# A change to a kernel

A Trainium2 kernel in raw Bass. Each change is traced through the code before it is run; then its result is given, and at the end why.

## The inputs

The reference program's inputs, by name, type and shape:

~~~text
x: float32 [32, 64, 256]
ctx_1024: float32 [32, 1601, 256]
L0_xattn_Wq: float32 [256, 256]
L0_xattn_Wk: float32 [256, 256]
L0_xattn_Wv: float32 [256, 256]
L0_attn_Wq: float32 [256, 64]
L0_attn_Wk: float32 [256, 64]
L0_attn_Wv: float32 [256, 256]
L0_ffn_w1: float32 [1024, 256]
L0_ffn_conv_w: float32 [1024, 1, 3]
L0_ffn_conv_b: float32 [1024]
L0_ffn_w2: float32 [256, 1024]
L1_xattn_W_kv: float32 [256, 512]
L1_xattn_W_q: float32 [256, 256]
L1_xattn_W_proj: float32 [256, 256]
L1_xattn_b_proj: float32 [256]
L1_attn_Wq: float32 [16, 16, 16]
L1_attn_Wk: float32 [16, 16, 16]
L1_attn_Wv: float32 [16, 16, 16]
L1_attn_W_O: float32 [256, 256]
L1_ffn_router_w: float32 [8, 256]
L1_ffn_gate_w: float32 [8, 1024, 256]
L1_ffn_up_w: float32 [8, 1024, 256]
L1_ffn_down_w: float32 [8, 256, 1024]
~~~

## The kernel

This version passes the check below. Parts that the changes do not touch are left out, as marked.

~~~python
from contextlib import ExitStack
import concourse.bass as bass
from concourse import mybir
ALU = mybir.AluOpType
ACT = mybir.ActivationFunctionType
F32 = mybir.dt.float32
F32R = mybir.dt.float32r
I32 = mybir.dt.int32
BF16 = mybir.dt.bfloat16
AX = mybir.AxisListType.X
P = 128
B, S, D = 32, 64, 256
NK = 1601
NKP = NK + 1
TILES = B * S // P
KT = D // P
KEY_TILES = -(-NK // P)
LAST_KEYS = NK - (KEY_TILES - 1) * P
HEADS, HD = 16, 16
PAIRS = HEADS // 2
HPT = P // HD
HID = 1024
HT = HID // P
EXPERTS = 8
CHUNK = 512
CHUNKS = B * S // CHUNK
TPC = CHUNK // P
BPC = CHUNK // S
UJ = HT // 2
UW = 2 * KT * UJ * P + UJ * D
UP_GATE = 2 * KT * UJ * P
SLOT_TILE = 256
SUBS = SLOT_TILE // P
SLOT_TILES = (2 * B * S - EXPERTS) // SLOT_TILE + EXPERTS
UNITS = 2 * SLOT_TILES
ROW = D + 4
RAWS = 3
TOKEN_BUFS = 3
VW = HD + 1
EPS = 1e-5
MASKED = -1e30
# ... lines 42 to 55 stand in the diff
HPQ = HEADS // QUARTERS
WEIGHTS = dict(sq=64, sk=64, sv=D, cq=D, hq=P, hk=P, hv=P, router=EXPERTS)
A_WEIGHTS = ("sq", "sk", "sv")
def at_head(h):
    return (2 * (h // 4 % 2) + h // 8) * 4 * S + h % 4 * S
def keys_of(t):
    return P if t < KEY_TILES - 1 else LAST_KEYS
class Tally:
    def __init__(self, **per):
        self.base, self.done, self.trip, self.per = 0, 0, None, per
        self.rate = 0
    def up(self, n=1):
        self.done += n
        return self.now()
    def now(self, less=0):
        fixed = self.base + self.done - less
        return fixed if self.trip is None else self.trip * self.rate + fixed
    def enter(self, phase, trip, first=0):
        self.rate = self.per.get(phase, 0)
        self.base, self.done, self.trip = self.base + self.done - first * self.rate, 0, trip
    def leave(self, phase, trips, first=0):
        assert self.done == self.rate, (phase, self.done, self.rate)
        self.base, self.done, self.trip = self.base + (first + trips) * self.rate, 0, None
def build(nc, io, out):
    ctx = ExitStack()
    with ctx:
        def sb(name, shape, dt=F32):
            return ctx.enter_context(nc.sbuf_tensor(name, shape, dt))
        def sem(name):
            return ctx.enter_context(nc.semaphore(name))
        x = sb("x", [P, TILES, D])
        ident = sb("ident", [P, P])
# ... lines 88 to 97 left out
        w = {n: sb("w_" + n, [P, KT, width]) for n, width in WEIGHTS.items() if n not in A_WEIGHTS}
# ... lines 99 to 105 left out
        cat = sb("cat", [P, D])
        attn_ch = sb("attn_ch", [P, KT, P])
        shift = sb("shift", [P, HEADS * S // 2], BF16)
        m8 = sb("m8", [P, 4, 32])
# ... lines 110 to 131 left out
        inc_et = sb_m("inc_et", [P, EXPERTS, TILES])
        place = sb_m("place", [P, TILES, EXPERTS])
        mask = sb_m("mask", [P, TILES, EXPERTS])
        slot_f = sb_m("slot_f", [P, 2, TILES])
        slot_i = sb_m("slot_i", [P, 2, TILES], I32)
        tile_no = sb_m("tile_no", [P, SLOT_TILES])
        past = sb_m("past", [P, EXPERTS + 1, SLOT_TILES])
        chosen = sb_m("chosen", [P, EXPERTS, SLOT_TILES])
        expert_f = sb_m("expert_f", [P, SLOT_TILES])
        expert_u = sb_m("expert_u", [P, SLOT_TILES], I32)
        tile_gate = sb_m("tile_gate", [P, SLOT_TILES])
        spans = sb_m("spans", [P, 3 * EXPERTS])
        rt = sb_m("rt", [P, 5 * TILES * EXPERTS])
        rsmall = sb_m("rsmall", [P, 56])
        moments_m = sb_m("moments_m", [P, TILES, 6])
        mv_m = sb_m("mv_m", [P, TILES, 2])
        rstd_m = sb_m("rstd_m", [P, 2, TILES])
        xnT_m = [sb_m(f"xnT_m{n}", [P, KT, P]) for n in range(TPC)]
        phase_m.close()
        phase_b, sb_b = scope()
        ctx_raw = sb_b("ctx_raw", [P, NKP])
        ctx_hi = sb_b("ctx_hi", [P, KT, NKP], F32R)
        ctx_lo = sb_b("ctx_lo", [P, KT, NKP], F32R)
        vals = sb_b("vals", [P, 2, KEY_TILES * HEADS * VW + HD])
        k_hi = sb_b("k_hi", [P, 2, KT, NKP], F32R)
        k_lo = sb_b("k_lo", [P, 2, KT, NKP], F32R)
        probs = sb_b("probs", [P, PROBS, HEADS * S])
        qbd_hi = sb_b("qbd_hi", [P, 2, KT, HPT * S], F32R)
        qbd_lo = sb_b("qbd_lo", [P, 2, KT, HPT * S], F32R)
        q_hi = sb_b("q_hi", [P, KT, P], F32R)
        q_lo = sb_b("q_lo", [P, KT, P])
# ... lines 163 to 169 stand in the diff
        attn4 = sb_b("attn4", [P, 4, P])
        phase_b.close()
        ctxT = sb("ctxT", [P, 2, KT * NKP])
        ctxN = sb("ctxN", [P, 2, KEY_TILES, D])
        work = sb("work", [P, 2, KT * NKP])
        hq_buf = sb("hq_buf", [P, 2048])
        identb = sb("identb", [P, P], BF16)
        big = sb("big", [P, 4096])
        w_a = {n: sb("w_" + n, [P, KT, width]) for n, width in WEIGHTS.items() if n in A_WEIGHTS}
        w.update(w_a)
        fold = sb("fold", [P, KT, D])
        vout = sb("vout", [P, KT, D])
        convw = sb("convw", [P, HT, 3])
        convb = sb("convb", [P, HT])
        w1q = sb("w1q", [P, KT, HID], BF16)
        w2q = sb("w2q", [P, HT, D], BF16)
        stat_s = sb("stat_s", [P, 6])
        mv_s = sb("mv_s", [P, 2])
        rstd_s = sb("rstd_s", [P, 2])
        moments_f = sb("moments_f", [P, TPC, 6])
        mv_f = sb("mv_f", [P, TPC, 2])
        rstd_f = sb("rstd_f", [P, 2, TPC])
        PS = ctx.enter_context(nc.psum_tensor("PS", [P, 8 * 512], F32))
        slots_d = nc.dram_tensor("slots_d", (SLOT_TILES * SLOT_TILE, ROW), F32).ap()
        sum_d = nc.dram_tensor("sum_d", (B * S + SLOT_TILE, D), F32).ap()
        def bank(n, width=512, rows=slice(0, P), at=0):
            return PS[rows, 512 * n + at:512 * n + at + width]
        ctxTv = ctxT[:, :, :].rearrange("p b (k n) -> p b k n", k=KT)
        ctxNf = ctxN[:, :, :, :].rearrange("p b t n -> p (b t n)")
        probsA = big[:, 0:NK]
        probsAT = big[:, 1664:1664 + KEY_TILES * P].rearrange("p (t q) -> p t q", q=P)
        qkT = big[:, 3328:3584].rearrange("p (k t) -> p k t", k=KT)
        att = cat[:, :]
# ... lines 203 to 229 left out
        def vals_of(n, t):
            all_of = vals[:, n, 0:KEY_TILES * HEADS * VW].rearrange("p (t h d) -> p t h d", h=HEADS, d=VW)
# ... lines 232 to 240 left out
        S_ = {n: sem(n) for n in """
# ... lines 242 to 244 left out
            qk_ps qk_ready scores_ps nmax_ready probsA_ready pT_ps pT_ready av_ps att_ready attT_ps attT_ready outA_ps x_done
# ... lines 246 to 248 left out
            wkv_hi_ready wkv_lo_ready ctx_hi_ready ctx_lo_ready proj_ps k_raw_ready k_hi_ready k_lo_ready v_ready mx_ps mx_red m8_ready m8T_ps shift_ready
            qB_ps qB_ready q_hi_ready q_lo_ready qbd_hi_ready qbd_lo_ready sc_ps pr_ready pv_done sums_ready den_ps cp_zero cp_in ones_ready attn_ready
            po_ps sqkv_ps sqkv_ready skbd_ready s4_ps s4_masked p4_ready p4T_ps p4T_ready o4_ps cat_ready wo_ps
# ... lines 252 to 275 left out
        def _(sp):
# ... lines 277 to 293 left out
            for h in range(HEADS):
                g, j = divmod(h, 4)
                sp.dma_start(w_cp4[32 * j:32 * j + HD, g, :], io["w_cp"][h % HPT * HD:h % HPT * HD + HD, h // HPT, :]).then_inc(s.cp_in, 16)
            for a in range(KT):
                if a:
                    sp.wait_ge(s.ctx_lo_ready, a * CTX_PARTS)
                sp.dma_start(ctx_raw[:, :], io["ctxT"][0, :, a * NKP:(a + 1) * NKP]).then_inc(s.ctxB_in, 16)
                if not a:
                    sp.wait_ge(s.x_done, XDONE_F)
                    sp.dma_start(wkv_raw, io["w_kv"]).then_inc(s.wkv_in, 16)
            sp.wait_ge(s.ids_ready, 4)
            for k in range(SUBS):
                sp.dma_start(slots_d.rearrange("(i s p) c -> s p i c", s=SUBS, p=P)[k],
                             pad_rows[:, k, None, :].broadcast_to([P, SLOT_TILES, ROW])).then_inc(s.pads_in, 16)
            with sp.Fori(1, B) as n:
                for a in range(KT):
                    sp.wait_ge(s.ctx_lo_ready, n * (KT * CTX_PARTS) + a * CTX_PARTS)
                    sp.dma_start(ctx_raw[:, :], io["ctxT"][bass.ds(n, 1), :, a * NKP:(a + 1) * NKP].rearrange("b p n -> (b p) n"))\
                      .then_inc(s.ctxB_in, 16)
            sp.wait_ge(s.x_done, XDONE_B)
# ... lines 314 to 343 left out
        def _(g):
# ... lines 345 to 354 left out
            g.memset(m8[:, :, :], 0.0).then_inc(s.consts_ready, 1)
# ... lines 356 to 388 left out
            def rsqrt_tiles(mv, rstd, tiles):
                g.wait_ge(s.ln_var, var.up(tiles))
                g.tensor_tensor(rstd[:, 0, :], mv[:, :, 1], eps[:, 0:1].broadcast_to([P, tiles]), ALU.add).then_inc(s.pool_step, 1)
                g.wait_ge(s.pool_step, step.up())
                g.tensor_tensor(rstd[:, 1, :], rstd[:, 0, :], neghalf[:, 0:1].broadcast_to([P, tiles]), ALU.pow).then_inc(s.ln_rstd, 1)
# ... lines 394 to 409 left out
            rows = Tally(F=2)
            with g.Fori(0, CHUNKS) as c:
                enter("F", c)
                hsc.enter("F", c)
                rows.enter("F", c)
# ... lines 415 to 422 left out
                g.wait_ge(s.rows_ready, rows.up(2))
# ... lines 424 to 429 left out
            scp = Tally(B=2 * KEY_TILES)
# ... lines 431 to 433 left out
            def split_keys(n):
                for p, (_, a, chunk) in enumerate(K_PIECES):
                    c, width = PROJ_CHUNKS[chunk]
                    g.wait_ge(s.k_hi_ready, kp.up())
                    g.tensor_tensor(k_lo[:, n, a, c:c + width], k_raw[p % 2][:, 0:width], k_hi[:, n, a, c:c + width].bitcast(F32),
                                    ALU.subtract).then_inc(s.k_lo_ready, 1)
            def split_ctx(part):
                a, half = divmod(part, CTX_PARTS)
                cols = slice(half * (NKP // CTX_PARTS), (half + 1) * (NKP // CTX_PARTS))
                g.wait_ge(s.ctx_hi_ready, ctp.up())
                g.tensor_tensor(ctx_lo[:, a, cols], ctx_raw[:, cols], ctx_hi[:, a, cols].bitcast(F32), ALU.subtract).then_inc(s.ctx_lo_ready, 1)
            def spread_queries(b):
                for to, part, done in ((qbd_hi, q_hi[:, :, :].bitcast(F32), s.qbd_hi_ready), (qbd_lo, q_lo[:, :, :], s.qbd_lo_ready)):
                    g.tensor_tensor(to[:, b, :, :].rearrange("p a (h q) -> p a h q", h=HPT),
                                    part[:, :, None, b * S:b * S + S].broadcast_to([P, KT, HPT, S]),
                                    head_of[:, None, :, None].broadcast_to([P, KT, HPT, S]), ALU.mult).then_inc(done, 1)
            def split_queries():
# ... lines 451 to 453 left out
                g.wait_ge(s.q_lo_ready, qb.now())
            def spread_keys(q):
                a, h = divmod(q * HPQ, HPT)
                if q >= 2:
                    g.wait_ge(s.s4_ps, s4p.up())
                g.tensor_tensor(skbd[q % 2], skT[:, a, None, :].broadcast_to([P, HPQ, P]),
                                head_of[:, h:h + HPQ, None].broadcast_to([P, HPQ, P]), ALU.mult).then_inc(s.skbd_ready, 1)
            def pool_pair(first, last):
                if not first:
                    g.wait_ge(s.sc_ps, scp.now())
# ... lines 464 to 480 left out
                if not last:
# ... lines 482 to 488 left out
                    g.wait_ge(s.sc_ps, scp.now() + KEY_TILES)
                    spread_queries(0)
                scp.up(2 * KEY_TILES)
# ... lines 492 to 495 left out
            for part in range(KT * CTX_PARTS):
                split_ctx(part)
            split_keys(0)
            for part in range(KT * CTX_PARTS):
                split_ctx(part)
# ... lines 501 to 543 left out
        def _(act):
            names = dict(xn_ps=dict(A=1, B=2, M=TPC), xs_ps=dict(A=1), qk_ps=dict(A=1), nmax=dict(A=1), attT=dict(A=1), qkv=dict(A=1),
                         snmax=dict(A=1), spT=dict(A=1),
                         xqT=dict(F=TPC), rows=dict(F=2), conv=dict(F=HT),
                         proj=dict(B=2 * len(PIECES)), sc=dict(B=2 * KEY_TILES), pv=dict(B=2),
# ... lines 549 to 572 left out
            def copy_qkv():
                act.wait_ge(s.qkv_ps, T["qkv"].up())
                act.copy(qk_s, bank(1, 256, slice(0, 64), 256)).then_inc(s.qkv_ready, 1)
# ... lines 576 to 583 left out
            def act_pair_a(first, last):
# ... lines 585 to 587 left out
                act.activation(probsA, PS[:, 2048:2048 + NK], ACT.Exp, bias=small[:, 1:2], scale=1 / 16,
# ... lines 589 to 612 left out
            with act.Fori(0, CHUNKS) as c:
# ... lines 614 to 618 left out
                act.wait_ge(s.rows_ps, T["rows"].up())
# ... lines 620 to 623 left out
                act.wait_ge(s.rows_ps, T["rows"].up())
                act.copy(rowscale, bank(5)).then_inc(s.rows_ready, 1)
            leave("F", CHUNKS)
            def evac(piece, n):
# ... lines 628 to 631 left out
                if kind == "k":
                    c, width = PROJ_CHUNKS[b]
                    p = pieces_evac[0] - 1
                    if p >= 2:
                        act.wait_ge(s.k_lo_ready, T["k_lo"].now() + p - 1)
                    act.copy(k_raw[p % 2][:, 0:width], bank(at, width)).then_inc(s.k_raw_ready, 1)
                    act.copy(k_hi[:, n, a, c:c + width], bank(at, width)).then_inc(s.k_hi_ready, 1)
                elif b - a == 2:
                    act.copy(vals_of(n, slice(a, b))[:, :, :, 0:HD], bank(at).rearrange("p (t h d) -> p t h d", h=HEADS, d=HD)).then_inc(s.v_ready, 1)
                else:
                    act.copy(vals_of(n, a)[0:LAST_KEYS, :, 0:HD], bank(at, D, slice(0, LAST_KEYS)).rearrange("p (h d) -> p h d", d=HD)).then_inc(s.v_ready, 1)
            def round_ctx(part):
                a, half = divmod(part, CTX_PARTS)
                cols = slice(half * (NKP // CTX_PARTS), (half + 1) * (NKP // CTX_PARTS))
                if half == 0:
# ... lines 647 to 677 left out
            def act_pair(first, last):
                for b in range(2):
# ... lines 680 to 688 left out
                    for t in range(KEY_TILES):
                        g = b * KEY_TILES + t
                        rows = slice(0, keys_of(t))
                        act.wait_ge(s.sc_ps, T["sc"].up())
                        act.activation(probs[rows, t % PROBS, :], PS[rows, 1024 * (t % 2):1024 * (t % 2) + 1024],
# ... lines 694 to 709 left out
            for part in range(KT * CTX_PARTS):
                round_ctx(part)
# ... lines 712 to 715 left out
            for part in range(KT * CTX_PARTS):
                round_ctx(part)
# ... lines 718 to 751 left out
            def round_hidden(m):
                u, pair = divmod(m, 2)
# ... lines 754 to 756 left out
                act.copy(h_hi[u % 2][:, 2 * pair:2 * pair + 2, :], hidden[m % 2][:, :, :]).then_inc(s.h_hi_ready, 1)
# ... lines 758 to 774 left out
        def _(pe):
            names = dict(xn=dict(A=1, B=2, M=TPC), xnT=dict(A=1, B=2, M=TPC), xs=dict(A=1), xsT=dict(A=1), qk=dict(A=1), probsA=dict(A=1), pT=dict(A=4),
                         att=dict(A=1), attT=dict(A=1), qkv=dict(A=2), sp=dict(A=1), spT=dict(A=1),
                         xq=dict(F=TPC), xqT=dict(F=TPC), diag=dict(F=2), h_scaled=dict(F=HT), hmax=dict(F=1), hq=dict(F=HT),
                         k_sb=dict(B=2 * len(K_PIECES)), v_sb=dict(B=2 * len(V_PIECES)), mx=dict(B=2 * MAX_UNITS), m8=dict(B=2), shift=dict(B=8),
                         qbd=dict(B=2), pr=dict(B=2 * KEY_TILES),
                         attn=dict(B=2), sums=dict(B=2), sqkv=dict(B=3), skbd=dict(B=QUARTERS), s4_masked=dict(B=QUARTERS), p4=dict(B=QUARTERS * HPQ), p4T=dict(B=QUARTERS),
                         cat=dict(B=QUARTERS), x_done=dict(A=2, F=TPC, B=3),
# ... lines 783 to 817 left out
            def project_s():
                pe.wait_ge(s.xsT_ready, T["xsT"].up())
                for n, m in enumerate(("sq", "sk")):
                    for k in range(KT):
                        pe.matmul(bank(1, P, slice(0, 64), 256 + n * P), w[m][:, k, :], xsT[:, k, :], start=k == 0, stop=k == KT - 1)
# ... lines 823 to 831 left out
            def weigh_s():
                pe.wait_ge(s.spT_ready, T["spT"].up())
                pe.matmul(bank(2, D, at=256), pT_s, v_s, start=True, stop=True).then_inc(s.so_ps, 1)
                T["x_done"].up()
            def pe_pair_a(first, last):
                pe.wait_ge(s.qk_ready, T["qk"].up())
                pe.wait_ge(s.ctxT_in, T["ctx"].up(16))
                for n, (c, width) in enumerate(KEY_CHUNKS):
                    for k in range(KT):
                        for b in range(2):
                            mm = pe.matmul(bank(4 + n, width, slice(b * S, b * S + S)), qkT[:, k, b * S:b * S + S],
                                           ctxTv[:, b, k, c:c + width], start=k == 0, stop=k == KT - 1)
# ... lines 844 to 848 left out
                for t in range(KEY_TILES):
                    to = (5, 6, 7, 0)[t // 4]
                    mm = pe.transpose(bank(to, P, slice(0, keys_of(t)), (t % 4) * P), probsA[:, t * P:t * P + keys_of(t)], ident[:, :])
                    if t % 4 == 3 or t == KEY_TILES - 1:
# ... lines 853 to 855 left out
                pe.wait_ge(s.ctxN_in, T["ctx"].now())
                for t in range(KEY_TILES):
                    if t % 4 == 0:
                        pe.wait_ge(s.pT_ready, T["pT"].up())
                    rows = slice(0, keys_of(t))
                    for b in range(2):
                        mm = pe.matmul(bank(4, D, slice(b * S, b * S + S)), probsAT[rows, t, b * S:b * S + S], ctxN[rows, b, t, :],
                                       start=t == 0, stop=t == KEY_TILES - 1)
# ... lines 864 to 880 left out
                T["x_done"].up()
# ... lines 882 to 897 left out
            with pe.Fori(0, CHUNKS) as c:
# ... lines 899 to 927 left out
                for k in range(TPC):
                    if k >= 2:
                        pe.wait_ge(s.x_done, T["x_done"].up())
                    for j in range(HT):
                        mm = pe.matmul(bank(6 + k % 2, D), hq[:, j, k * P:k * P + P], w2q[:, j, :], start=j == 0, stop=j == HT - 1)
                    mm.then_inc(s.o_ps, 1)
                T["x_done"].up(2)
            leave("F", CHUNKS)
            count = [0]
            def project(piece, n):
                kind, a, b = piece
                at = 6 - count[0] % 2
                count[0] += 1
                p = count[0] - 1
                if p >= 2 and p - 2 < len(K_PIECES):
                    pe.wait_ge(s.k_hi_ready, T["k_sb"].now() + p - 1)
                elif p >= 2:
                    pe.wait_ge(s.v_ready, T["v_sb"].now() + p - 1 - len(K_PIECES))
                if kind == "k":
                    c, width = PROJ_CHUNKS[b]
                    cols = slice(a * P, a * P + P)
                    for k in range(KT):
                        pe.matmul(bank(at, width), wkv_hi[:, k, cols], ctx_hi[:, k, c:c + width], start=k == 0, stop=False)
                        pe.matmul(bank(at, width), wkv_hi[:, k, cols], ctx_lo[:, k, c:c + width], start=False, stop=False)
                        mm = pe.matmul(bank(at, width), wkv_lo[:, k, cols], ctx_hi[:, k, c:c + width], start=False, stop=k == KT - 1)
                else:
                    for t in range(a, b):
                        rows = slice(0, keys_of(t))
                        keys = slice(t * P, t * P + keys_of(t))
                        to = bank(at, D, rows, (t - a) * D)
                        for k in range(KT):
                            pe.matmul(to, ctx_hi[:, k, keys], wkv_hi[:, k, D:2 * D], start=k == 0, stop=False)
                            pe.matmul(to, ctx_hi[:, k, keys], wkv_lo[:, k, D:2 * D], start=False, stop=False)
# ... lines 961 to 974 stand in the diff
                pe.wait_ge(s.pr_ready, T["pr"].up())
                for g in range(4):
                    for j in range(4):
                        h = 4 * g + j
                        mine = (t * HEADS + h) * VW
                        mm = pe.matmul(bank(4, S, slice(32 * j, 32 * j + 32), g * S), vals[rows, n, mine:mine + 32],
                                       probs[rows, t % PROBS, at_head(h):at_head(h) + S],
                                       start=t == 0 and g == 0, stop=t == KEY_TILES - 1, skip_group_check=True)
                if t == KEY_TILES - 1:
                    mm.then_inc(s.pv_done, 1)
            def end_batch(n, fin):
                pe.wait_ge(s.sums_ready, T["sums"].up())
                if n == 0 and fin:
                    pe.wait_ge(s.p4T_ready, T["p4T"].now() + 1)
                pe.matmul(bank(7, D), spread[:, :, :].rearrange("p j d -> p (j d)"), sums_sb[:, :], start=True, stop=True).then_inc(s.den_ps, 1)
            def finish(g):
                if g == 0:
                    pe.wait_ge(s.attn_ready, T["attn"].up(2))
                    pe.wait_ge(s.cp_in, 16 * HEADS)
                    for k in range(4):
                        mm = pe.matmul(bank(7, D), attn4[:, k, :], w_cp4[:, k, :], start=k == 0, stop=k == 3)
                    mm.then_inc(s.po_ps, 1)
                if g == 2:
                    transpose_xn(7)
                if g == 3:
                    pe.wait_ge(s.v_ready, T["v_sb"].now())
                    pe.wait_ge(s.xnT_ready, T["xnT"].up())
                    for n, m in enumerate(("hq", "hk")):
                        for a in range(KT):
                            pe.matmul(bank(7, P, at=(2 * n + a) * P), w[m][:, a, :], xnT[:, a, :], start=True, stop=True)
                    for a in range(KT):
                        mm = pe.matmul(bank(6, P, at=a * P), xnT[:, a, :], w["hv"][:, a, :], start=True, stop=True)
                    mm.then_inc(s.sqkv_ps, 1)
                if g in (4, 6, 8, 10):
                    q = (g - 4) // 2
                    if q == 0:
                        pe.wait_ge(s.k_lo_ready, T["k_sb"].now())
# ... lines 1012 to 1023 left out
                if g in (7, 9, 11, 13):
                    q = (g - 7) // 2
                    if q:
                        pe.wait_ge(s.cat_ready, T["cat"].up())
                    if q in (0, 3):
                        pe.wait_ge(s.v_ready, T["v_sb"].now())
                    pe.wait_ge(s.p4T_ready, T["p4T"].up())
                    for k in range(HPQ):
                        mm = pe.matmul(bank(5, HD, at=k * HD), p4T[:, k, :], v4[:, (q * HPQ + k) * HD:(q * HPQ + k + 1) * HD], start=True, stop=True)
                    mm.then_inc(s.o4_ps, 1)
                if g == 15:
                    T["s4_masked"].up()
                    pe.wait_ge(s.cat_ready, T["cat"].up())
                    pe.matmul(bank(7, 1), ones[:, :], ones[:, 0:1], start=True, stop=True)
                    catv = cat[:, :].rearrange("p (i r) -> p r i", r=4)
                    for r in range(4):
                        for b in range(2):
                            rows = slice(b * S, b * S + S)
                            mm = pe.matmul(bank(5 + b, D, rows), catv[rows, r, :], wo[rows, r, :], start=r == 0, stop=r == 3)
                    mm.then_inc(s.wo_ps, 1)
                    T["x_done"].up(3)
            def prepare(g):
                if g == 19:
                    transpose_xn(7)
                if g == 20:
                    pe.wait_ge(s.xnT_ready, T["xnT"].up())
                    for o in range(KT):
                        for k in range(KT):
                            mm = pe.matmul(bank(7, P, at=o * P), w["cq"][:, k, o * P:o * P + P], xnT[:, k, :], start=k == 0, stop=k == KT - 1)
                    mm.then_inc(s.qB_ps, 1)
            def pe_batch(n, first, last):
                ahead = not (last and n == 1)
                pieces = list(PIECES) if ahead else []
                count[0] = 0
                pe.wait_ge(s.k_lo_ready, T["k_sb"].now())
                pe.wait_ge(s.qbd_hi_ready, T["qbd"].up())
# ... lines 1060 to 1077 stand in the diff
                for piece in pieces:
                    project(piece, 1 - n)
                if ahead:
                    T["k_sb"].up(len(K_PIECES))
                    T["v_sb"].up(len(V_PIECES))
                pe.wait_ge(s.shift_ready, T["shift"].up(4))
                for t in range(KEY_TILES):
                    rows = slice(0, keys_of(t))
                    keys = slice(t * P, t * P + keys_of(t))
                    halves = [(r, slice(64 * r, 64 * r + 64)) for r in range(2)]
                    for r, part in halves:
                        pe.matmul(bank(2 * (t % 2) + r, 512, rows), onesb[part, rows], shift[part, :], start=True, stop=False, skip_group_check=True)
                    for a in range(KT):
                        for keys_part, queries in ((k_hi, qbd_hi), (k_hi, qbd_lo), (k_lo, qbd_hi)):
                            for r, part in halves:
                                mm = pe.matmul(bank(2 * (t % 2) + r, 256, rows, a * 256), keys_part[part, n, a, keys],
                                               queries[part, n, a, r * 256:r * 256 + 256], start=False, stop=keys_part is k_lo, skip_group_check=True)
                    mm.then_inc(s.sc_ps, 1)
                    if t >= 1:
                        weigh(n, t - 1)
                    if not first:
                        finish(n * KEY_TILES + t)
                    if not last:
                        prepare(n * KEY_TILES + t)
            def pe_pair(first, last):
                for n in range(2):
                    pe_batch(n, first, last)
            pe.wait_ge(s.x_done, XDONE_F)
            prepare(19)
            prepare(20)
            count[0] = 0
            pe.wait_ge(s.wkv_lo_ready, 1)
            pe.wait_ge(s.ctx_lo_ready, T["ctxB"].up(KT * CTX_PARTS))
            for piece in PIECES:
                project(piece, 0)
# ... lines 1113 to 1120 left out
            weigh(1, KEY_TILES - 1)
            end_batch(1, True)
# ... lines 1123 to 1148 left out
            def up_and_gate(u):
                gate_hi, up_hi, _ = unit_parts(unit_hi[u % 2])
                gate_lo, up_lo, _ = unit_parts(unit_lo[u % 2])
# ... lines 1152 to 1155 left out
                for pair in range(2):
                    m = 2 * u + pair
                    if m >= 2:
                        pe.wait_ge(s.hidden_ready, m - 1)
                    for at, hi, lo, done in ((m % 2, gate_hi, gate_lo, s.g_ps), (2 + m % 2, up_hi, up_lo, s.u_ps)):
                        for j in range(2):
                            to = bank(at, SLOT_TILE, at=j * SLOT_TILE)
                            for k in range(KT):
                                cols = slice((2 * pair + j) * P, (2 * pair + j) * P + P)
# ... lines 1165 to 1168 left out
            def down(u):
                _, _, out_hi = unit_parts(unit_hi[u % 2])
                _, _, out_lo = unit_parts(unit_lo[u % 2])
                i, half = divmod(u, 2)
                pe.wait_ge(s.h_lo_ready, 2 * (u + 1))
                pe.wait_ge(s.down_lo, u + 1)
                for n in range(SUBS):
                    if not half and i:
                        pe.wait_ge(s.eo_ready, (i - 1) * SUBS + n + 1)
                    cols = slice(n * P, n * P + P)
                    for j in range(UJ):
                        pe.matmul(bank(4 + n, D), h_hi[u % 2][:, j, cols], out_hi[:, j, :], start=j == 0 and half == 0, stop=False)
                        pe.matmul(bank(4 + n, D), h_hi[u % 2][:, j, cols], out_lo[:, j, :], start=False, stop=False)
                        mm = pe.matmul(bank(4 + n, D), h_lo[u % 2][:, j, cols], out_hi[:, j, :], start=False, stop=j == UJ - 1 and half == 1)
# ... lines 1183 to 1192 left out
        def _(v):
            names = dict(step=dict(A=7, F=43, B=21),
                         rstd=dict(A=2, F=1, B=2), scores=dict(A=1), pT=dict(A=4), probsA=dict(A=1), av=dict(A=1), outA=dict(A=1),
                         ss=dict(A=1), sp=dict(A=1), so=dict(A=1), x_done=dict(A=2, F=TPC, B=3),
                         rows=dict(F=2), h_ps=dict(F=HT), mid=dict(F=HT), silu=dict(F=HT), hmaxT=dict(F=1), o=dict(F=TPC), odd=dict(F=HT // 2),
                         mx=dict(B=2 * MAX_UNITS), m8T=dict(B=2), den=dict(B=2),
# ... lines 1199 to 1243 left out
            for n, r in enumerate((w1_raw, w2_raw)):
                v.tensor_reduce(small[:, 86 + n:87 + n], r, AX, ALU.add, apply_absolute_value=True).then_inc(s.vec_step, 1)
# ... lines 1246 to 1262 left out
            def norm_s(xi):
                v.wait_ge(s.x_done, T["x_done"].now())
# ... lines 1265 to 1267 left out
            def mask_s():
# ... lines 1269 to 1271 left out
                v.tensor_reduce(small[:, 4:5], s_s, AX, ALU.max).then_inc(s.vec_step, 1)
                v.wait_ge(s.vec_step, own())
                v.tensor_scalar(small[:, 5:6], small[:, 4:5], -1 / 8, None, ALU.mult).then_inc(s.snmax_ready, 1)
            def add_s(xi):
# ... lines 1276 to 1279 left out
                v.scalar_tensor_tensor(xi, bank(2, D, at=256), small[:, 7:8], xi, ALU.mult, ALU.add).then_inc(s.x_done, 1)
                T["x_done"].up()
            def vec_pair_a(before, xi, after):
# ... lines 1283 to 1285 left out
                v.tensor_reduce(small[:, 0:1], PS[:, 2048:2048 + NK], AX, ALU.max).then_inc(s.vec_step, 1)
# ... lines 1287 to 1290 left out
                for q in range(4):
# ... lines 1292 to 1294 left out
                    else:
                        v.tensor_copy(probsAT[0:LAST_KEYS, 12, :], bank(0, P, slice(0, LAST_KEYS))).then_inc(s.pT_ready, 1)
# ... lines 1297 to 1306 left out
                v.tensor_tensor(xi, bank(3, D, at=256), xi, ALU.add).then_inc(s.x_done, 1)
                T["x_done"].up()
# ... lines 1309 to 1318 left out
            v.wait_ge(s.x_done, XDONE_A)
# ... lines 1320 to 1322 left out
            with v.Fori(0, CHUNKS) as c:
# ... lines 1324 to 1329 left out
                for k in range(TPC):
                    v.wait_ge(s.vec_step, own())
                    v.tensor_reduce(small[:, k:k + 1], xn_f[k], AX, ALU.max, apply_absolute_value=True).then_inc(s.vec_step, 1)
# ... lines 1333 to 1347 left out
                v.wait_ge(s.rows_ready, T["rows"].up())
# ... lines 1349 to 1356 left out
                v.tensor_reduce(hmax, hs.rearrange("p j t -> p t j"), AX, ALU.max, apply_absolute_value=True).then_inc(s.hmax_ready, 1)
                v.wait_ge(s.hmaxT_ps, T["hmaxT"].up())
                v.tensor_reduce(small[:, 16:20], bank(4).rearrange("p (k t) -> p k t", k=TPC), AX, ALU.max).then_inc(s.vec_step, 1)
                v.wait_ge(s.vec_step, own())
                v.tensor_scalar(small[:, 20:24], small[:, 16:20], 1e-5, None, ALU.max).then_inc(s.vec_step, 1)
                v.wait_ge(s.vec_step, own())
                v.reciprocal(small[:, 24:28], small[:, 20:24]).then_inc(s.vec_step, 1)
                v.wait_ge(s.vec_step, own())
                v.tensor_scalar(small[:, 28:32], small[:, 24:28], 127.0, None, ALU.mult).then_inc(s.vec_step, 1)
                v.tensor_scalar(small[:, 32:36], small[:, 20:24], small[:, 85:86], None, ALU.mult).then_inc(s.vec_step, 1)
                v.wait_ge(s.vec_step, T["step"].up(2))
                diagonals(28)
                v.wait_ge(s.rows_ready, T["rows"].up())
                for j in range(HT):
                    if j % 2:
                        v.wait_ge(s.odd_scaled, T["odd"].up())
                    else:
                        v.tensor_tensor(hs[:, j, :], hs[:, j, :], rowscale, ALU.mult).then_inc(s.vec_step, 1)
                        v.wait_ge(s.vec_step, own())
                    v.tensor_scalar(hq[:, j, :], hs[:, j, :], MAGIC, MAGIC, ALU.add, ALU.subtract).then_inc(s.hq_ready, 1)
                for k in range(TPC):
                    xk = x[:, bass.ds(c * TPC + k, 1), :].rearrange("p a n -> p (a n)")
                    v.wait_ge(s.o_ps, T["o"].up())
                    v.scalar_tensor_tensor(xk, bank(6 + k % 2, D), small[:, 32 + k:33 + k], xk, ALU.mult, ALU.add).then_inc(s.x_done, 1)
                T["x_done"].up(TPC)
                v.wait_ge(s.x_done, T["x_done"].now())
            leave("F", CHUNKS)
            def end_batch(b):
                v.wait_ge(s.den_ps, T["den"].up())
                v.reciprocal(inv_sb[:, :], bank(7, D)).then_inc(s.vec_step, 1)
                v.wait_ge(s.vec_step, own())
                v.tensor_tensor(attn4[:, :, b * S:b * S + S], sums_sb[:, :].rearrange("p (g q) -> p g q", g=4),
# ... lines 1389 to 1403 stand in the diff
                v.scalar_tensor_tensor(sh8[:, 1, :], bank(2, P), -1.0, sh8[:, 0, :], ALU.mult, ALU.subtract)\
                 .then_inc(s.vec_step, 1)
                v.wait_ge(s.vec_step, own())
                for r in range(2):
                    for part in range(2):
                        rows = slice(64 * r + 32 * part, 64 * r + 32 * part + PAIRS)
                        for a in range(KT):
                            mine = slice(rows.start + 4 * a + 2 * r, rows.start + 4 * a + 2 * r + 2)
                            ins = v.tensor_tensor(shift[rows, a * 256:a * 256 + 256].rearrange("p (h q) -> p h q", h=2),
                                                  sh8[rows, part, None, :].broadcast_to([PAIRS, 2, P]),
                                                  ident[rows, mine, None].broadcast_to([PAIRS, 2, P]), ALU.mult)
                        ins.then_inc(s.shift_ready, 1)
            def finish(g, xi):
                if g == 0:
                    v.wait_ge(s.po_ps, T["po"].up())
                    v.tensor_tensor(xi, bank(7, D), xi, ALU.add).then_inc(s.vec_step, 1)
                    v.wait_ge(s.vec_step, own())
                    v.tensor_tensor(xi, xi, bias_p[:, :], ALU.add).then_inc(s.x_done, 1)
                    v.wait_ge(s.x_done, T["x_done"].up())
                    v.tensor_copy(carrier_v[:, :], eps[:, :])
                    moments(xi)
                if g == 1:
                    normalize(xi).then_inc(s.xn_ready, 1)
                if g in (4, 6, 8, 10):
                    q = (g - 4) // 2
                    if q >= 2:
                        v.wait_ge(s.p4T_ps, T["p4T"].up())
                    v.wait_ge(s.s4_ps, T["s4"].up())
                    v.tensor_tensor(s4[q % 2], bank(6).rearrange("p (h t) -> p h t", h=HPQ),
                                    causal[:, None, :].broadcast_to([P, HPQ, P]), ALU.add).then_inc(s.vec_step, 1)
                    v.wait_ge(s.vec_step, own())
                    v.tensor_reduce(s4_max, s4[q % 2], AX, ALU.max).then_inc(s.vec_step, 1)
                    v.wait_ge(s.vec_step, own())
                    v.tensor_scalar(s4_nmax[q % 2], s4_max, -(HD ** -0.5), None, ALU.mult).then_inc(s.s4_masked, 1)
                if g in (7, 9, 11, 13):
# ... lines 1439 to 1443 left out
                    v.tensor_tensor(cat[:, q * HPQ * HD:(q + 1) * HPQ * HD].rearrange("p (h e) -> p h e", h=HPQ),
                                    bank(5, HPQ * HD).rearrange("p (h e) -> p h e", h=HPQ),
                                    s4_inv[q % 2][:, :, None].broadcast_to([P, HPQ, HD]), ALU.mult).then_inc(s.cat_ready, 1)
                if g == 15:
                    T["p4T"].up(2)
                    v.wait_ge(s.wo_ps, T["wo"].up())
                    for b in range(2):
                        rows = slice(b * S, b * S + S)
                        v.tensor_tensor(xi[rows, :], bank(5 + b, D, rows), xi[rows, :], ALU.add).then_inc(s.x_done, 1)
                    T["x_done"].up(2)
# ... lines 1454 to 1458 left out
            def vec_pair(before, after):
                for b in range(2):
                    maxima(b, before is None)
                    for t in range(KEY_TILES):
                        if before is not None:
                            finish(b * KEY_TILES + t, before)
                        if after is not None:
                            prepare(b * KEY_TILES + t, after)
# ... lines 1467 to 1477 left out
            end_batch(1)
            for g in range(16):
                finish(g, x[:, TILES - 1, :])
            v.wait_ge(s.x_done, XDONE_B)
# ... lines 1482 to 1493 left out
            def wide(a):
                return a[:, :, None].broadcast_to([P, TILES, EXPERTS])
            ranks = rank[:, None, :].broadcast_to([P, TILES, EXPERTS])
            v.tensor_reduce(rows16(0), logits, AX, ALU.max).then_inc(s.vec_step, 1)
# ... lines 1498 to 1500 left out
            def first_of_largest(p, largest, hot):
                v.tensor_reduce(largest, p, AX, ALU.max).then_inc(s.vec_step, 1)
# ... lines 1503 to 1507 left out
                v.tensor_reduce(rows16(32), rc, AX, ALU.max).then_inc(s.vec_step, 1)
# ... lines 1509 to 1528 left out
            v.tensor_reduce(rsmall[:, 0:EXPERTS], rc.rearrange("p t e -> p e t"), AX, ALU.add).then_inc(s.vec_step, 1)
            v.tensor_reduce(rsmall[:, EXPERTS:2 * EXPERTS], mask[:, :, :].rearrange("p t e -> p e t"), AX, ALU.add).then_inc(s.vec_step, 1)
# ... lines 1531 to 1549 left out
            v.tensor_tensor(past[:, 1:EXPERTS, :], ends[:, 0:EXPERTS - 1, None].broadcast_to([P, EXPERTS - 1, SLOT_TILES]),
                            tile_no[:, None, :].broadcast_to([P, EXPERTS - 1, SLOT_TILES]), ALU.is_le).then_inc(s.vec_step, 1)
            v.wait_ge(s.vec_step, T["step"].up(2))
            v.tensor_scalar(base, base, float(SLOT_TILE), None, ALU.mult).then_inc(s.vec_step, 1)
            v.tensor_reduce(expert_f[:, :], past[:, 1:EXPERTS, :].rearrange("p e i -> p i e"), AX, ALU.add).then_inc(s.vec_step, 1)
            v.wait_ge(s.vec_step, T["step"].up(2))
            v.tensor_scalar(expert_u[:, :], expert_f[:, :], 2.0, None, ALU.mult).then_inc(s.experts_ready, 1)
            v.tensor_tensor(tot_et[:, :, :], tot_et[:, :, :], base[:, :, None].broadcast_to([P, EXPERTS, TILES]), ALU.add).then_inc(s.vec_step, 1)
# ... lines 1558 to 1564 left out
            v.tensor_reduce(slot_f[:, 0, :], rc, AX, ALU.add).then_inc(s.vec_step, 1)
            v.tensor_reduce(slot_f[:, 1, :], rp, AX, ALU.add).then_inc(s.vec_step, 1)
# ... lines 1567 to 1576 left out
            v.tensor_tensor(chosen[:, :, :], chosen[:, :, :], rsmall[:, 32:40, None].broadcast_to([P, EXPERTS, SLOT_TILES]), ALU.mult).then_inc(s.vec_step, 1)
            v.wait_ge(s.vec_step, own())
            v.tensor_reduce(tile_gate[:, :], chosen[:, :, :].rearrange("p e i -> p i e"), AX, ALU.add).then_inc(s.gates_ready, 1)
# ... lines 1580 to 1591 left out
            def rest_of_hidden(m):
                u, pair = divmod(m, 2)
                v.wait_ge(s.h_hi_ready, m + 1)
                v.tensor_tensor(h_lo[u % 2][:, 2 * pair:2 * pair + 2, :], hidden[m % 2][:, :, :],
                                h_hi[u % 2][:, 2 * pair:2 * pair + 2, :].bitcast(F32), ALU.subtract).then_inc(s.h_lo_ready, 1)
# ... lines 1597 to 1627 left out
def kernel(**inputs):
# ... lines 1629 to 1633 left out
    def rows(m):
# ... lines 1635 to 1642 left out
    ctxT = np.zeros((B, P, KT, NKP), ctx.dtype)
    ctxT[:, :, :, :NK] = ctx.transpose(0, 2, 1).reshape(B, KT, P, NK).transpose(0, 2, 1, 3)
    ctxN = np.zeros((B, KEY_TILES * P, D), ctx.dtype)
    ctxN[:, :NK] = ctx
    ctxN = ctxN.reshape(B, KEY_TILES, P, D).transpose(0, 2, 1, 3)
    def unit(e, half):
        mine = slice(half * HID // 2, (half + 1) * HID // 2)
        three = a["L1_ffn_gate_w"][e, mine].T, a["L1_ffn_up_w"][e, mine].T, a["L1_ffn_down_w"][e, :, mine].T
        return np.concatenate([rows(m).reshape(P, -1) for m in three], axis=1)
    wo = a["L1_attn_W_O"].reshape(4, 64, D).transpose(1, 0, 2)
    arrays = {
        "x": a["x"].reshape(TILES, P, D).transpose(1, 0, 2),
        "ctxT": ctxT.reshape(B, P, KT * NKP),
        "ctxN": ctxN.reshape(B, P, KEY_TILES * D),
        "w_xqT": rows(a["L0_xattn_Wq"].T), "w_xkT": rows(a["L0_xattn_Wk"].T), "w_xv": rows(a["L0_xattn_Wv"]),
        "w_sq": rows(a["L0_attn_Wq"]), "w_sk": rows(a["L0_attn_Wk"]), "w_sv": rows(a["L0_attn_Wv"]),
        "w1T": rows(a["L0_ffn_w1"].T).reshape(P, -1), "w2T": rows(a["L0_ffn_w2"].T).reshape(P, -1),
        "conv_w": rows(a["L0_ffn_conv_w"].reshape(HID, 3)), "conv_b": a["L0_ffn_conv_b"].reshape(HT, P).T,
        "w_kv": rows(a["L1_xattn_W_kv"]).reshape(P, -1), "w_cq": rows(a["L1_xattn_W_q"]), "w_cp": rows(a["L1_xattn_W_proj"]),
        "b_p": np.broadcast_to(a["L1_xattn_b_proj"], (P, D)),
        "w_hq": by_head(a["L1_attn_Wq"]), "w_hk": by_head(a["L1_attn_Wk"]), "w_hv": by_head(a["L1_attn_Wv"]),
        "w_o": np.concatenate([wo, wo]),
        "w_router": rows(a["L1_ffn_router_w"].T),
        "experts": np.stack([unit(e, half) for e in range(EXPERTS) for half in range(2)]),
# ... lines 1667 to 1676 left out
~~~

## The check

Each version is built for the chip and then run in the instruction-level simulator with its race detector on. The run must end, and the outputs must be finite and agree with the reference within bounds. A version can fail by a data race, a semaphore race, a deadlock, NaN or inf, wrong values, a read of memory that it has not written, or a refusal by the build. The simulator fills memory that was never written with NaN and refuses most reads of bytes that still belong to an earlier tile.

## Change 1, to the kernel above

~~~diff
--- before.py
+++ after.py
@@ -42,14 +42,13 @@
 MAGIC = 12582912.0
 KEY_CHUNKS = [(c, min(512, NK - c)) for c in range(0, NK, 512)]
 HALF = NKP // 2 + NKP // 2 % 2
-MAX_CHUNKS = [(0, 512), (512, HALF - 512), (HALF, 512), (HALF + 512, NKP - HALF - 512)]
 PROJ_CHUNKS = [(0, HALF - 400), (HALF - 400, 400), (HALF, 400), (HALF + 400, NKP - HALF - 400)]
 CTX_PARTS = 2
-MAX_UNITS = 2 * PAIRS
+MAX_UNITS = 8
 K_PIECES = [("k", o, c) for o in range(KT) for c in range(len(PROJ_CHUNKS))]
 V_PIECES = [("v", t, min(t + 2, KEY_TILES)) for t in range(0, KEY_TILES, 2)]
 PIECES = K_PIECES + V_PIECES
-PIECE_AFTER = (0, 2, 3, 4, 5, 7, 9, 10, 12, 13, 15)
+PIECES_AFTER = (1, 1, 1, 2, 1, 2, 1, 1)
 CTX_STEPS = (1, 2, 6, 7)
 PROBS = 3
 QUARTERS = 4
@@ -163,7 +162,7 @@
         wkv_hi = sb_b("wkv_hi", [P, KT, 2 * D], F32R)
         wkv_lo = sb_b("wkv_lo", [P, KT, 2 * D], F32R)
         sideB = sb_b("sideB", [P, 3584])
-        mpart = sb_b("mpart", [P, PAIRS, 2])
+        mpart = sb_b("mpart", [P, PAIRS, 4])
         sh8 = sb_b("sh8", [P, 2, P], BF16)
         sums_sb = sb_b("sums", [P, D])
         inv_sb = sb_b("inv", [P, D])
@@ -961,14 +960,13 @@
                             mm = pe.matmul(to, ctx_lo[:, k, keys], wkv_hi[:, k, D:2 * D], start=False, stop=k == KT - 1)
                 mm.then_inc(s.proj_ps, 1)
             def maxima(n, u):
-                pair, half = divmod(u, 2)
-                if u >= 2:
-                    pe.wait_ge(s.mx_red, T["mx"].now() + u - 1)
-                for c, width in MAX_CHUNKS[2 * half:2 * half + 2]:
-                    at = 1024 * ((u + 1) % 2) + c - HALF * half
-                    at = PS[:, at:at + width]
-                    mm = pe.matmul(at, qbd_hi[:, n, pair // 4, (pair % 4) * P:(pair % 4) * P + P], k_hi[:, n, pair // 4, c:c + width],
-                                   start=True, stop=True)
+                a, part = divmod(u, 4)
+                if u:
+                    pe.wait_ge(s.mx_red, T["mx"].now() + u)
+                c, width = PROJ_CHUNKS[part]
+                for j in range(4):
+                    rows = slice(32 * j, 32 * j + 32)
+                    mm = pe.matmul(bank(j, width), qbd_hi[rows, n, a, j * P:j * P + P], k_hi[rows, n, a, c:c + width], start=True, stop=True)
                 mm.then_inc(s.mx_ps, 1)
             def weigh(n, t):
                 rows = slice(0, keys_of(t))
@@ -1060,18 +1058,22 @@
                 pe.wait_ge(s.qbd_lo_ready, T["qbd"].now())
                 if ahead:
                     pe.wait_ge(s.ctx_lo_ready, T["ctxB"].up(KT * CTX_PARTS))
+                if n == 0 and not first:
+                    pe.wait_ge(s.x_done, T["x_done"].now())
+                if n == 1 and not first:
+                    pe.wait_ge(s.cat_ready, T["cat"].now() + 1)
+                if ahead:
+                    project(pieces.pop(0), 1 - n)
+                if not (first and n == 0):
+                    weigh(1 - n, KEY_TILES - 1)
                 for u in range(MAX_UNITS):
                     maxima(n, u)
-                    if not (first and n == 0):
-                        if u == 0:
-                            weigh(1 - n, KEY_TILES - 1)
-                        if u == 2:
-                            end_batch(1 - n, not first)
-                    if ahead and u in PIECE_AFTER:
-                        project(pieces.pop(0), 1 - n)
+                    if u == 1 and not (first and n == 0):
+                        end_batch(1 - n, not first)
+                    if ahead:
+                        for _ in range(PIECES_AFTER[u]):
+                            project(pieces.pop(0), 1 - n)
                 T["mx"].up(MAX_UNITS)
-                if ahead:
-                    project(pieces.pop(0), 1 - n)
                 pe.wait_ge(s.m8_ready, T["m8"].up())
                 pe.matmul(bank(2, 1, at=511), ones[:, :], ones[:, 0:1], start=True, stop=True)
                 pe.transpose(bank(2, P), m8[:, :, :].rearrange("p c x -> p (c x)"), ident[:, :]).then_inc(s.m8T_ps, 1)
@@ -1389,15 +1391,15 @@
                                 inv_sb[:, :].rearrange("p (g q) -> p g q", g=4), ALU.mult).then_inc(s.attn_ready, 1)
             def maxima(b, first):
                 for u in range(MAX_UNITS):
-                    pair, half = divmod(u, 2)
-                    width = HALF if half == 0 else NK - HALF
-                    at = 1024 * ((u + 1) % 2)
+                    a, part = divmod(u, 4)
+                    width = min(PROJ_CHUNKS[part][1], NK - PROJ_CHUNKS[part][0])
                     v.wait_ge(s.mx_ps, T["mx"].up())
-                    v.tensor_reduce(mpart[:, pair, half:half + 1], PS[:, at:at + width], AX, ALU.max).then_inc(s.mx_red, 1)
-                    if u == 2 and not (first and b == 0):
+                    v.tensor_reduce(mpart[:, 4 * a:4 * a + 4, part], PS[:, 0:2048].rearrange("p (j x) -> p j x", j=4)[:, :, 0:width],
+                                    AX, ALU.max).then_inc(s.mx_red, 1)
+                    if u == 1 and not (first and b == 0):
                         end_batch(1 - b)
                 v.wait_ge(s.mx_red, T["mx"].now())
-                v.tensor_reduce(m8[:, :, 0:PAIRS], mpart[:, None, :, :].broadcast_to([P, 4, PAIRS, 2]), AX, ALU.max).then_inc(s.m8_ready, 1)
+                v.tensor_reduce(m8[:, :, 0:PAIRS], mpart[:, None, :, :].broadcast_to([P, 4, PAIRS, 4]), AX, ALU.max).then_inc(s.m8_ready, 1)
                 v.wait_ge(s.m8T_ps, T["m8T"].up())
                 v.tensor_scalar(sh8[:, 0, :], bank(2, P), -1.0, None, ALU.mult).then_inc(s.vec_step, 1)
                 v.wait_ge(s.vec_step, own())
~~~

### Trace

1. The hunks, in order.
   - Constants: `MAX_CHUNKS` goes, `MAX_UNITS` becomes 8, and `PIECES_AFTER` replaces `PIECE_AFTER`.
   - `mpart` grows to `[P, PAIRS, 4]`, 64 bytes more per partition.
   - PE `maxima`: four 32-row matmuls into banks 0 to 3, and a `mx_red` wait from u=1.
   - PE `pe_batch`: new `x_done` and `cat_ready` waits. A piece and `weigh` move ahead of the units, and `end_batch` moves to u=1.
   - Vector `maxima`: one reduce over four banks into `mpart`, `end_batch` at u=1, and a wider final reduce into `m8`.

2. Chunk arithmetic. NKP=1602 and HALF=801+1=802, so `PROJ_CHUNKS` is (0,402), (402,400), (802,400), (1202,400). Each fits a 512-column bank. Together the chunks cover 0..1601. Does the zero pad column 1601 enter the maximum? The vector width for part 3 is min(400, 1601-1202)=399, which excludes it. The matmul reads the pad of `k_hi`, which the k pieces write with the same chunk widths. All 1601 keys are covered.

3. Does a 32-row contraction give the same scores? `qbd` is the query part times `head_of`, with HPT=8 heads of 16 rows. Columns `j*P:j*P+P` hold heads 2j and 2j+1, since S=64. Their nonzero rows are 32j..32j+31, exactly `rows`. The dropped rows contributed zero. Pair 4a+j matches the old `pair // 4` and `pair % 4`, so `mpart[:, 4*a:4*a+4, part]` lands at the old pair index.

4. Operand legality. Both operands start at partitions 0, 32, 64 or 96, and the output starts at partition 0. The Trainium skill's TensorE page measures four K=32 row tiles and lists those start positions as legal. M is 128 and N is 402 or 400, both even. The operands stay F32R, as in the former full-height matmul and the 64-row score matmuls.

5. Can concurrent row tiles collide in PSUM? The PSUM page says different row tiles writing one bank × quadrant collide. Here tile j writes only bank j. In the next unit tile j again writes bank j, after the `mx_red` wait. Only the fourth matmul increments `mx_ps`; does that cover the other three? The TensorE page states that matmuls complete in program order even across tiles, so one increment on the last is enough.

6. Unit handshake with T base m.
   - u=0: no wait.
   - u=1: PE waits `mx_red` m+1, which the vector posts after reading unit 0 from all four banks.
   - u=4: waits m+4, with a=1 and part=0.
   - u=7: waits m+7.
   
   The vector waits `mx_ps` m+1..m+8, and then `mx_red` at m+8 before the `m8` reduce. `names` uses `2*MAX_UNITS` on both engines, 16 per pair, and PE does `up(8)` per batch. The later bank 2 matmul and transpose wait for `m8_ready`, which follows all eight reads.

7. Are banks 0 to 3 free at u=0? The preceding batch's scores for t=12 lie in banks 0 and 1, and for t=11 in banks 2 and 3. Formerly u=0 used banks 2 and 3 and `weigh(1 - n, KEY_TILES - 1)` came before u=1. Now `weigh` stands before u=0. It waits for `pr_ready` of tile 12, and the wait for tile 11 was passed earlier. ScalarE has therefore finished with all four banks. The vector's read of bank 2 for `sh8` precedes `shift_ready`, waited on before those scores. In the very first batch `XDONE_F` precedes, and no scores exist yet.

8. Piece count. `K_PIECES` has 8 and `V_PIECES` 7, so 15 in all. The new order pops 1 first, then 1+1+1+2+1+2+1+1=10, leaving 4 for `for piece in pieces`. The old order popped 11+1=12, leaving 3. Nothing is lost, and order and bank alternation 6,5,6... stay as they were.

9. Is bank 6 free for the earlier first piece? The first piece used to follow u=0 and `weigh`. Three users of banks 5 and 6 matter.
   - The previous batch's pieces 13 and 14: where another batch came before, `weigh` of tile 11 waited for an activation. The lines that place the evacuations before the activations in `act_pair` are left out, but `ctx_lo_ready` is also waited on at the same spot as before. In the first batch the waits in front of piece 0 are unchanged.
   - `wo_ps` results from finish 15 sit in banks 5 and 6 and are read by the vector, which posts `x_done`. PE waits for it at n=0.
   - At n=1, `s4` in bank 6 is read at vector step 10 and `o4` of q=2 in bank 5 at step 11. PE waits for `cat_ready` now()+1.

10. Values of these waits. At n=1, cat was raised at g=9 and g=11, so the target is 3. The vector posts the third in finish(11), before `maxima(1)`, and PE issued its `o4_ps` at g=11. It is reachable, and it implies step 10's read is complete through the `vec_step` waits. For `x_done`, the first looped pair has no finish behind it: trip 1 with first=1 gives the F total. Later trips add 3 per finished pair (one at step 0, two at step 15). All were issued before the vector enters the next `maxima(0)`. No cycle forms.

11. Does moving `end_batch` deadlock? PE runs piece 0, weigh (`pv_done`), u0, piece 1, u1, then the wait for `sums_ready`. Formerly only piece 0 stood before that wait, so whatever piece ScalarE takes before copying the sums is already produced. Piece 1 needs no evacuation wait, since p=1. Vector: after reducing unit 1 it waits for `den_ps`, which PE issues after unit 1 and before unit 2. Both sides test u==1 under the same first-batch condition. Bank 7 is guarded at n=1 by `p4T_ready` now()+1, as before; at n=0 its earlier `qB` result was consumed before `qbd_hi_ready`.

12. Double pieces. After u=3 two pieces go out, indices 4 and 5. Piece 5 waits for `k_hi_ready` base+4, meaning pieces 0..3 are evacuated. ScalarE's own `k_lo_ready` wait depends on GpSimd splitting earlier keys, not on a maximum unit. From p=10 the waits switch to `v_ready` base+p-9, 1 for p=10, which is piece 8. Correct.

13. Vector shapes. The input view is `[P,4,width]` at stride 512 and the output `[P,4]` at stride 4, all fp32. The final input `[P,4,PAIRS,4]` has the same rank as before and reduces to `[P,4,8]`. All 32 `mpart` elements are written by eight units before the read. The next batch overwrites `mpart` only after `m8T_ps`, which depends on `m8_ready`.

14. Weighing. The riskiest access is u=0 writing banks 0 to 3 just after the scores, closed by the moved `weigh` with its `pr_ready` wait. Next is the early piece into bank 6, closed by the `x_done` and `cat_ready` waits. The residual risk lies in left-out ScalarE ordering. The forecast is a pass.

Verdict before the run: it passes the check (chance of passing: 83 in 100).

### Result

The version passed the check. It also gave the right result on a Trainium2 chip.

## Why change 1 passed

A near version failed with a data race:

~~~text
PsumBankConflict: PSUM bank conflict (core 0): PE WRITE(PS) and the earlier DVE READ(PS) both use PSUM bank 5, partitions 0-31, and nothing orders them: the earlier instruction is DVE instruction #810 and engine PE is only synchronized with DVE instructions through #808.
Prior Instruction I-12377 : DVE TensorTensor wait:S[o4_ps]>=R[DVE_tmp_12337] out=[dt.float32@cat_set+128:[[256, 128], [1, 64]]] in=[dt.float32@PS_set+2560:[[4096, 128], [1, 64]], dt.float32@small_set+60:[[96, 128], [1, 4], [0, 16]]] op=AluOpType.mult  update:S[cat_ready]++1
[cut]
~~~

From that version to this one:

~~~diff
--- before.py
+++ after.py
@@ -1059,4 +1059,8 @@
                 if ahead:
                     pe.wait_ge(s.ctx_lo_ready, T["ctxB"].up(KT * CTX_PARTS))
+                if n == 0 and not first:
+                    pe.wait_ge(s.x_done, T["x_done"].now())
+                if n == 1 and not first:
+                    pe.wait_ge(s.cat_ready, T["cat"].now() + 1)
                 if ahead:
                     project(pieces.pop(0), 1 - n)
~~~

The place most easily broken is piece 1, which `project` writes to bank 5 (`at = 6 - count[0] % 2`). Before the change it followed `maxima(n, 2)`, whose `mx_red` wait for base+1 put it after the vector's first reduce, and so after `finish(11)`. Now it follows u=0, which has no `mx_red` wait.

At n=1, bank 5 still holds the `o4_ps` result of q=2 until the vector multiplies it into `cat`. The near version's message names that read: PS offset 2560 is 512*5, and `cat_set+128` is q*HPQ*HD = 2*64. Its prior instruction is DVE #810, while PE was ordered only through #808. The printed part does not name the PE write, which is likely piece 1.

`pe.wait_ge(s.cat_ready, T["cat"].now() + 1)` closes it. PE has counted two at g=9 and g=11, so the target is the third increment in that pair, the one #810 carries. The vector posts it in `finish(11)`, before its `maxima`, so the wait can be met.

The deciding rule is in the message and the Trainium skill's PSUM page: two engines on one bank and quadrant must be ordered. The `x_done` wait guards the n=0 side, where `wo_ps` used banks 5 and 6; a version lacking only that wait was not run.

The trace in hindsight. The forecast was right. Steps 9 and 10 decided it: they name "`o4` of q=2 in bank 5 at step 11", derive the target 3 and place the third post in `finish(11)`. The near run confirms that this read needed the new wait. The gap is emphasis: step 9 asks about bank 6 and the first piece, and step 14 repeats "the early piece into bank 6", while the conflict reported is in bank 5, likely with piece 1. Step 9's evacuation order and part of step 11's ordering rested on left-out lines. The pass settles the doubts about that ordering, the handshake and the `end_batch` move for the checker, and the correct result on the chip supports the row-tiled matmuls.

To carry over. When work is moved ahead of a semaphore wait in a PE stream, check every later write to a shared PSUM bank that the wait had also ordered, the second piece in the other bank as well as the first.
